# A change to a kernel

A Trainium2 kernel in raw Bass. Each change is traced through the code before it is run; then its result is given, and at the end why.

## The inputs

The reference program's inputs, by name, type and shape:

~~~text
x: float32 [32, 128, 128]
ctx_1024: float32 [32, 128, 128]
mask_BxS2_if1: int32 [32, 128]
L0_attn_W_in: float32 [128, 512]
L0_attn_conv_w: float32 [256, 1, 4]
L0_attn_conv_b: float32 [256]
L0_attn_W_x: float32 [256, 96]
L0_attn_W_dt: float32 [64, 256]
L0_attn_b_dt: float32 [256]
L0_attn_W_out: float32 [256, 128]
L0_attn_A_log: float32 [256, 16]
L0_attn_D: float32 [256]
L0_xattn_Wq: float32 [128, 128]
L0_xattn_Wk: float32 [128, 128]
L0_xattn_Wv: float32 [128, 128]
L0_xattn_Wo: float32 [128, 128]
L0_xattn_bo: float32 [128]
L0_ffn_gate_w: float32 [8, 128]
L0_ffn_w1: float32 [8, 512, 128]
L0_ffn_w2: float32 [8, 128, 512]
L0_ffn_w3: float32 [8, 512, 128]
~~~

## The kernel

This version passes the check below. Parts that the changes do not touch are left out, as marked.

~~~python
import concourse.bass as bass
from concourse import mybir
from contextlib import ExitStack
F32 = mybir.dt.float32
BF16 = mybir.dt.bfloat16
I32 = mybir.dt.int32
U32 = mybir.dt.uint32
ALU = mybir.AluOpType
ACT = mybir.ActivationFunctionType
AX = mybir.AxisListType
P = 128
B, L, D = 32, 128, 128
S = 4
G = B // S
T = S * L
DIN, NST, DTR, KCONV = 256, 16, 64, 4
H, HD = 16, 8
E, F = 8, 512
FC = F // P
STRIDE = B * L + P
NT = (2 * B * L + E * (P - 1)) // P + 1
# ... lines 22 to 29 left out
HT = 2 * L
HK = 64
def build(nc, a, out):
    ctx = ExitStack()
    with ctx:
# ... lines 35 to 41 left out
        taps = sb("taps", [P, 2, KCONV])
# ... lines 43 to 60 left out
        rope = sb("rope", [P, 4, L])
        causal = sb("causal", [P, L])
# ... lines 63 to 78 left out
        rotk = sb("rotk", [P, 2, T])
# ... lines 80 to 83 left out
        xT = sb("xT", [P, S, L])
# ... lines 85 to 111 left out
        rdenT = sb("rdenT", [P, 2, L])
        rden_wide = sb("rden_wide", [P, 2, P])
        pad = sb("pad", [P, T])
        mbias = sb("mbias", [P, S, L], BF16)
        nmax = sb("nmax", [P, 2, H])
        den = sb("den", [P, 2, H])
        prob = sb("prob", [P, 2, 4, 4, L])
        w2 = prob[:, :, :, :, :].rearrange("p a j c m -> p (a j) c m")
        pT = sb("pT", [P, 2, 4, L])
# ... lines 121 to 145 left out
        gsum = hst[:, 2, T + B * E:T + B * E + 2 * B].rearrange("p (b k) -> p b k", k=2)
        erow = sb("erow", [P, E])
        cnt = sb("cnt", [P, E])
        k128 = sb("k128", [P, B])
        full = hst[:, 2, 0:E * B].rearrange("p (a b) -> p a b", b=B)
        ntile = sb("ntile", [P, E])
        ones8 = sb("ones8", [P, E])
        cum = sb("cum", [P, E])
        jrow = sb("jrow", [P, NT + 8])
        ind = hst[:, 0, 0:(NT + 8) * E].rearrange("p (a b) -> p a b", b=E)
        jump = sb("jump", [P, E])
        wsum = hst[:, 1, 0:(NT + 8) * E].rearrange("p (a b) -> p a b", b=E)
        t_e = sb("t_e", [P, NT + 8])
        t_row = sb("t_row", [P, NT + 8])
        j128 = sb("j128", [P, NT + 8])
        table = sb("table", [P, 2, NT + 8], I32)
        free = qk[:, :, :].rearrange("p i t -> p (i t)")
        xs = free[:, 0:4 * ROW].rearrange("p (b d) -> p b d", b=4)
        xsT = free[:, 4 * ROW:4 * ROW + 2 * P].rearrange("p (b n) -> p b n", b=2)
        sl = zabs
        gg = zpos
        w13 = u
        ys = aoT[:, 0:4 * D].rearrange("p (b d) -> p b d", b=4)
        spare = sb("spare", [P, 8])
        place = sb("place", [P, 8])
        dest = sb("dest", [P, 8], I32)
        yk = [x.rearrange("p k (s d) -> p (k s) d", s=S) for x in (c_rep[:, 0:2, :], u[:, 0], u[:, 1], sres[:, 0])]
        fstats = pT[:, 1, 0, 0:2 * S * 6].rearrange("p (b s k) -> p b s k", b=2, k=6)
        fmv = pT[:, 1, 1, 0:2 * S * 2].rearrange("p (b s k) -> p b s k", b=2, k=2)
        frstd = pT[:, 1, 2, 0:2 * S].rearrange("p (b s) -> p b s", b=2)
        flnv = pT[:, 1, 3, 0:S]
        fin = (x1, x1b)
        pair_a = ctx.enter_context(nc.psum_tensor("pair_a", [P, 2, 512], F32))
        pair_b = ctx.enter_context(nc.psum_tensor("pair_b", [P, 2, 512], F32))
        y_ps = ctx.enter_context(nc.psum_tensor("y_ps", [P, 2, 512], F32))
        bank = [x[:, i] for x in (pair_a, pair_b, y_ps) for i in range(2)]
        bank += [ctx.enter_context(nc.psum_tensor(f"bank{i}", [P, 512], F32))[:, :] for i in (6, 7)]
        xg = nc.dram_tensor("xg", (E * STRIDE + P, ROW), F32, kind="Internal").ap()
        y2 = nc.dram_tensor("y2", (2 * B * L + (NT + 1) * P, D), F32, kind="Internal").ap()
        d_dram = nc.dram_tensor("d_dram", (G, DIN, T), F32, kind="Internal").ap()
# ... lines 186 to 192 stand in the diff
        pad_sb mask_sb s_ps s_neg p_sb den_sb rden_sb rden_wide_sb pT_ps pT_sb pTd_sb pv_ps rdenT_ps rdenT_sb rdenTd_sb aoT_sb wo_ps
        ln2_stat ln2_var ln2_log ln2_rstd x2_sb x2T_ps x2T_sb lg_ps lg_sb route rank_ps pos_sb row_sb scat
        tail tail_store table_sb table_link gap_sb gexp_sb gate_link
        xs_load0 xs_load1 xs_load2 xs_load3 xsT_ps xsT_sb up_ps w1_sb w3_sb silu_sb gate_sb y_ps_s y_sb place_sb dest_sb y_out0 y_out1 y_out2 y_out3
        yk_load0 yk_load1 yk_load2 yk_load3 yk_sb yk_pool_sb acc_ps f_stat f_var f_log f_rstd fin_sb fin_store0 fin_store1""".split()
        s = {n: sem(n) for n in names}
        xr = a["x"].rearrange("(g s) t d -> g t s d", s=S)
        cr = a["ctx_1024"].rearrange("(g s) t d -> g t s d", s=S)
        mr = a["mask"].rearrange("(g t) -> g t", t=T)
        outr = out.rearrange("(g s) t d -> g t s d", s=S)
        block = ctx.enter_context(nc.Block())
        W_LOADS, W_LATER = [], []
        def load(dst, src):
            W_LOADS.append((dst, src))
        def load_later(dst, src):
            W_LATER.append((dst, src))
        load(w_in[:, :], a["W_in"])
        load(taps[:, :, :], a["conv_w"])
        load(conv_b[:, :], a["conv_b"])
        load(w_x[:, :, :], a["W_x"])
        load(w_dt[0:DTR, :], a["W_dt"])
        load(b_dt[:, :], a["b_dt"])
        load_later(w_out[:, :, :], a["W_out"])
        load(a_log[:, :, :], a["A_units"])
        load(d_col[:, :], a["D"])
        for dst, n in ((wqT, "WqT"), (wqrT, "WqrT"), (wkT, "WkT"), (wkrT, "WkrT"), (wvT, "WvT"), (woT, "WoT")):
            load_later(dst[:, :], a[n])
        load_later(bo_b[:, :], a["bo"].partition_broadcast(P))
        load_later(rope[:, :, :], a["rope"])
        load_later(gate_wT[:, :], a["gate_wT"])
        NW, NL = len(W_LOADS), len(W_LATER)
        def pair(k):
            return y_ps if k == 0 else (pair_a, pair_b)[k % 2]
        def values_bank(t):
            return 6 if t == S - 1 else t % 2
        def ring(k):
            return places[k % 8]
        def by_halves(x):
            return x.rearrange("p (r i y t) -> p r y i t", r=2, i=2, y=2)
        def in_order(x):
# ... lines 233 to 242 left out
        def at(eng, name, count):
            if count > 0:
                eng.wait_ge(s[name], count)
# ... lines 246 to 250 left out
        def _(sp):
            early(sp, "fin_store0 fin_store1")
            sp.dma_start(xn[0], xr[0]).then_inc(s["x_load0"], 16)
            for dst, src in W_LOADS[::2]:
                sp.dma_start(dst, src).then_inc(s["w_load"], 16)
            sp.dma_start(xn[1], xr[1]).then_inc(s["x_load1"], 16)
            for dst, src in W_LATER:
                sp.dma_start(dst, src).then_inc(s["w_later"], 16)
            sp.dma_start(cn[:, :, :], cr[0]).then_inc(s["ctx_load"], 16)
            sp.dma_start(mask_b[:, :], mr[0].partition_broadcast(P)).then_inc(s["mask_load"], 16)
            sp.dma_start(xn[2], xr[2]).then_inc(s["x_load2"], 16)
# ... lines 262 to 291 left out
            sp.dma_start(cn[:, :, :], cr[1]).then_inc(s["ctx_load"], 16)
            for m in range(G - 1):
                at(sp, "pad_sb", m + 1)
                sp.dma_start(mask_b[:, :], mr[m + 1].partition_broadcast(P)).then_inc(s["mask_load"], 16)
# ... lines 296 to 304 left out
                if m + 2 < G:
                    at(sp, "cT_ps", m + 2)
                    sp.dma_start(cn[:, :, :], cr[m + 2]).then_inc(s["ctx_load"], 16)
# ... lines 308 to 359 left out
        def _(pool):
            g_ = nc.gpsimd
# ... lines 362 to 366 left out
            link(g_.memset(ident[:, :], 0.0))
            link(g_.affine_select(out=ident[:, :], in_=ident[:, :], compare_op=ALU.not_equal, fill=1.0, base=0,
                                  pattern=[[-1, P]], channel_multiplier=1))
            link(g_.memset(causal[:, :], 0.0))
            link(g_.affine_select(out=causal[:, :], in_=causal[:, :], compare_op=ALU.is_ge, fill=NEG, base=0,
                                  pattern=[[-1, L]], channel_multiplier=1))
            link(g_.memset(ones_b[:, :], 1.0))
            link(g_.affine_select(out=tri[:, :], in_=ones_b[:, :], compare_op=ALU.is_gt, fill=0.0, base=0,
                                  pattern=[[1, P]], channel_multiplier=-1))
            link(g_.memset(zrow[:, :], 0.0))
            link(g_.iota(zrow[:, D:D + 1], pattern=[[1, 1]], base=2 * B * L, channel_multiplier=1, allow_small_or_imprecise_dtypes=True))
            link(g_.memset(zrow[:, D + 1:D + 2], -1.0))
            link(g_.memset(eps_col[:, :], EPS))
            link(g_.memset(one_col[:, :], 1.0))
            link(g_.memset(ones8[:, :], 1.0))
            link(g_.iota(iota8[:, :], pattern=[[1, E]], base=0, channel_multiplier=0, allow_small_or_imprecise_dtypes=True))
            link(g_.iota(base[:, :], pattern=[[STRIDE, E]], base=0, channel_multiplier=0, allow_small_or_imprecise_dtypes=True))
            link(g_.iota(erow[:, :], pattern=[[STRIDE, E]], base=0, channel_multiplier=0, allow_small_or_imprecise_dtypes=True))
            link(g_.iota(x2_all[:, :, D], pattern=[[2 * L, B]], base=0, channel_multiplier=2, allow_small_or_imprecise_dtypes=True))
            link(g_.iota(k128[:, :], pattern=[[P, B]], base=0, channel_multiplier=0, allow_small_or_imprecise_dtypes=True))
            link(g_.iota(jrow[:, :], pattern=[[1, NT + 8]], base=0, channel_multiplier=0, allow_small_or_imprecise_dtypes=True))
            link(g_.memset(v_block[:, :, :, :], 0.0))
            def step_sum(m):
                at(pool, "softp", m + 1)
                g_.tensor_tensor(delta[:, :, :], zpos[:, :, :], zabs[:, :, :], ALU.add).then_inc(s["delta_sb"], 1)
            def step_times_u(m):
                at(pool, "delta_sb", m + 1)
                at(pool, "u_sb", 2 * m + 2)
                for y in range(2):
                    last = g_.tensor_tensor(in_order(du[:, :, :])[:, :, :, y, :], tokens(delta[:, :, :])[:, :, :, y, :],
                                            tokens(u[:, m % 2])[:, :, :, y, :], ALU.mult)
                last.then_inc(s["du_sb"], 1)
            def step_resets(m):
                at(pool, "du_sb", m + 1)
                for h in range(2):
                    last = g_.memset(delta[:, h, :].rearrange("p (s t) -> p s t", s=S)[:, :, 0:1], RESET)
                last.then_inc(s["delta_set"], 1)
            def diagonals(m, r):
                at(pool, "btok_sb", m + 1)
                at(pool, "bu_ps", NU * (m - 1) + NB * (r + 1))
                for t in (2 * r, 2 * r + 1):
                    last = g_.tensor_tensor(b_diag[:, t], diag64[:, :].unsqueeze(1).broadcast_to((P, NST, HK)),
                                            b_tok[:, t, :].unsqueeze(2).broadcast_to((P, NST, HK)), ALU.mult)
                last.then_inc(s["bdiag_sb"], 1)
            def times_c(m, k):
                r = k // NB
                at(pool, "h_sb", NU * m + k + 1)
# ... lines 414 to 419 stand in the diff
            def masked(g):
                at(pool, "mask_load", 16 * g + 16)
                g_.tensor_scalar(pad[:, :], mask_b[:, :], 0.0, NEG, ALU.is_equal, ALU.mult).then_inc(s["pad_sb"], 1)
            def mask_bias(g):
                at(pool, "pad_sb", g + 1)
                at(pool, "s_ps", 16 * g)
                g_.tensor_tensor(mbias[:, :, :], pad[:, :].rearrange("p (s t) -> p s t", s=S),
                                 causal[:, :].unsqueeze(1).broadcast_to((P, S, L)), ALU.add).then_inc(s["mask_sb"], 1)
            def add_k(g):
                at(pool, "rotk_sb", 2 * g + 2)
                at(pool, "k_heads_sb", 4 * g)
                g_.tensor_tensor(qk[:, 1, :], rotk[:, 0, :], rotk[:, 1, :], ALU.add).then_inc(s["k_sb"], 1)
            def add_bo(g):
                at(pool, "x1_sb", S * g + S)
                at(pool, "wo_ps", 2 * g)
                g_.tensor_tensor(x1b[:, :, :], x1[:, :, :], bo_b[:, :].unsqueeze(1).broadcast_to((P, S, D)), ALU.add).then_inc(s["x1b_sb"], 1)
            def scatter(w, which=range(2 * S)):
                at(pool, "pos_sb", w + 1)
                at(pool, "row_sb", w + 1)
                for i in which:
                    t, k = divmod(i, 2)
                    pool.indirect_dma_start(xg[:, :], bass.IndirectOffsetOnAxis(ap=pos[:, t, k:k + 1], axis=0),
                                            x2_all[:, w * S + t, :], None).then_inc(s["scat"], 16)
            pool.wait_ge(s["dve_const"], 4)
            diagonals(0, 0)
            diagonals(0, 1)
            add_k(0)
            masked(0)
            mask_bias(0)
            for m in range(G):
# ... lines 450 to 455 stand in the diff
                        if k == 8:
                            step_times_u(e)
                        if k == 9:
                            step_resets(e)
                if e is not None:
                    at(pool, "hc_last", m + 1)
                    diagonals(e, 0)
                if m >= 2:
                    scatter(m - 2, (0,))
                if e is not None:
                    diagonals(e, 1)
                if m >= 2:
                    scatter(m - 2, (1, 2, 3, 4))
                add_q(m, 1)
                if m >= 2:
                    scatter(m - 2, (5,))
                add_bo(m)
                if m >= 2:
                    scatter(m - 2, (6,))
                if e is not None:
                    add_k(e)
                if m >= 2:
                    scatter(m - 2, (7,))
                if e is not None:
                    masked(e)
                    mask_bias(e)
            scatter(G - 2)
            scatter(G - 1)
            with pool.Fori(0, NT // 8) as it:
                for b in range(8):
                    pool.wait_ge(s["y_sb"], 2 + it * 8 + b + 1)
                    plain(pool)
                    pool.indirect_dma_start(y2[:, :], bass.IndirectOffsetOnAxis(ap=dest[:, b:b + 1], axis=0),
                                            ys[:, b % 4, :], None).then_inc(s[f"y_out{b % 4}"], 16)
            def weighted(g):
                at(pool, f"yk_load{g % 4}", 16 * (g // 4) + 16)
                if not g:
                    pool.wait_ge(s["gate_link"], 9)
                rows = yk[g % 4].rearrange("p (s k) d -> p s k d", k=2)[:, 2:S, 1, :]
                g_.tensor_tensor(rows, rows, gates_all[:, g * S + 2:g * S + S, 1:2].broadcast_to((P, 2, D)), ALU.mult).then_inc(s["yk_pool_sb"], 1)
            for g in range(G):
                weighted(g)
        @block.scalar
        def _(act):
            A = nc.scalar.activation
            for dst, src in W_LOADS[1::2]:
                act.dma_start(dst, src).then_inc(s["w_load"], 16)
            act.wait_ge(s["w_load"], 16 * NW)
            act.wait_ge(s["pool_const"], 19)
            A(a_neg[:, :, :], a_log[:, :, :], ACT.Exp).then_inc(s["act_const"], 1)
            def x_in(c, b):
                at(act, "xT_ps", c + 1)
                A(xT[:, :, :], bank[b].rearrange("p (s t) -> p s t", s=S), ACT.Copy).then_inc(s["xT_sb"], 1)
            def u_silu(c, h):
                at(act, "taps_sb", 6 * c + 3 * h + 3)
                A(u[:, c % 2, h, :], u[:, c % 2, h, :], ACT.Silu, bias=conv_b[:, h:h + 1]).then_inc(s["u_sb"], 1)
            def sres_direct(c, h, b):
                at(act, "res_ps", 2 * c + h + 1)
                A(sres[:, c, h, :], bank[b], ACT.Silu).then_inc(s["sres_direct"], 1)
# ... lines 515 to 520 stand in the diff
            def silus_u(c):
                nc.scalar.preload_act_table_set("silu_and_others")
                for h in range(2):
                    u_silu(c, h)
            def silus_res(c):
                at(act, "res_sb", 2 * (c - 2) + 2)
                A(sres[:, c % 3], sres[:, c % 3], ACT.Silu).then_inc(s["sres_sb"], 1)
                nc.scalar.preload_act_table_set("natural_log_exp_and_others")
            def dtl_out(m, b):
                at(act, "dtl_ps", m + 1)
                at(act, "c_store", 64 * m)
                at(act, "btok_sb", m)
                A(dtl[0:DTR, :], bank[b][0:DTR, :], ACT.Copy).then_inc(s["dtl_sb"], 1)
            def step_parts(m, h, b):
                at(act, "delta_store", 16 * m)
                at(act, "duT_ps", 2 * m)
                at(act, "z_ps", 2 * m + h + 1)
                z = bank[b]
                A(zabs[:, h, :], z, ACT.Abs, bias=b_dt[:, h:h + 1])
                A(zpos[:, h, :], z, ACT.Relu, bias=b_dt[:, h:h + 1]).then_inc(s["z_sb"], 1)
            def step_exp(m, h):
                at(act, "z_sb", 2 * m + h + 1)
                A(zabs[:, h, :], zabs[:, h, :], ACT.Exp, scale=-1.0).then_inc(s["zexp_sb"], 1)
            def step_log(m):
                at(act, "zexp_sb", 2 * m + 2)
                A(zabs[:, :, :], zabs[:, :, :], ACT.Ln, bias=one_col[:, :]).then_inc(s["softp"], 1)
            def btok_out(m, b):
                at(act, "btok_ps", m + 1)
                at(act, "bdiag_sb", 2 * m)
                A(b_tok[:, :, :], bank[b][:, 0:S * 2 * NST].rearrange("p (s n) -> p s n", s=S)[:, :, 0:NST], ACT.Copy).then_inc(s["btok_sb"], 1)
            def c_out(m, b):
                at(act, "dtl_ps", m + 1)
                for r in range(2):
                    last = A(c_copy[:, toks[r]].rearrange("p (y i t) -> p y i t", y=2, i=2), by_halves(bank[b][DTR:DTR + 2 * NST, :])[:, r], ACT.Copy)
                last.then_inc(s["c_sb"], 1)
            def duT_out(m, r, b):
                at(act, "duT_ps", 2 * m + r + 1)
                at(act, "bu_ps", NU * (m - 1) + NB * (r + 1))
                A(du_tok[:, r].rearrange("p i c -> p (i c)"), bank[b], ACT.Copy).then_inc(s["duT_sb"], 1)
            def decay(m, k, qs):
# ... lines 561 to 563 left out
                for q in qs:
                    last = A(by_state(decays[:, k % 3, :])[:, :, q, :], delta_rep[:, b, toks[r]].rearrange("p (i t) -> p i t", i=2), ACT.Exp,
                             scale=a_neg[:, q, b:b + 1])
                if qs[-1] == NQ - 1:
                    last.then_inc(s["decay_sb"], 1)
            def ln_scale1(g, r):
                at(act, "ln1_var", 2 * g + r + 1)
                A(lnv1[:, seqs[r]], mv1[:, seqs[r], 1], ACT.Ln, bias=eps_col[:, :]).then_inc(s["ln1_log"], 1)
                at(act, "ln1_log", 2 * g + r + 1)
                A(rstd1[:, seqs[r]], lnv1[:, seqs[r]], ACT.Exp, scale=-0.5).then_inc(s["ln1_rstd"], 1)
            def ln_scale2(w):
                at(act, "ln2_var", w + 1)
                A(lnv2[:, :], mv2[:, :, 1], ACT.Ln, bias=eps_col[:, :]).then_inc(s["ln2_log"], 1)
                at(act, "ln2_log", w + 1)
                A(rstd2[:, :], lnv2[:, :], ACT.Exp, scale=-0.5).then_inc(s["ln2_rstd"], 1)
            def own_k(g, j):
                at(act, "k_sb", g + 1)
                at(act, "y_sum", 4 * g + 3)
                A(k_heads[:, j, :], qk[:, 1, :], ACT.Copy, scale=own[:, j:j + 1]).then_inc(s["k_heads_sb"], 1)
            def v_out(g):
                at(act, "v_ps", g + 1)
                at(act, "pv_ps", S * g)
                A(v_own, bank[7].rearrange("p (c j d) -> p c j d", j=4, d=HD), ACT.Copy).then_inc(s["v_sb"], 1)
            def x1_in(g, r):
                at(act, "x1T_ps", 2 * g + r + 1)
                A(x1T[:, toks[r]], bank[(7, 1)[r]][:, HT:], ACT.Copy).then_inc(s["x1T_sb"], 1)
            def exps(g, t, k):
# ... lines 591 to 595 left out
                for h in range(8 * k, 8 * k + 8):
# ... lines 597 to 600 left out
                    last = A(prob[:, t % 2, c, j, :], bank[2 + c][:, j * L:(j + 1) * L], ACT.Exp, bias=nmax[:, t % 2, h:h + 1], **mine)
                    if j == 3:
                        last.then_inc(s["p_sb"], 1)
            def pT_out(g, t, c):
# ... lines 605 to 608 left out
                A(pT_half[c // 2][:, 0], bank[6].rearrange("p (j q) -> p j q", j=4), ACT.Copy).then_inc(s["pT_sb"], 1)
            def widen(g, t):
                at(act, "rden_sb", S * g + t + 1)
                A(rden_wide[:, t % 2, :].rearrange("p (h d) -> p h d", h=H), rden[:, t % 2, :].unsqueeze(2).broadcast_to((P, H, HD)),
                  ACT.Copy).then_inc(s["rden_wide_sb"], 1)
            def rdenT_out(g, t):
                at(act, "rdenT_ps", S * g + t + 1)
                A(rdenT[:, t % 2], bank[(t + 1) % 2][:, 2 * P:3 * P], ACT.Copy).then_inc(s["rdenT_sb"], 1)
            def x2_in(w):
                at(act, "x2T_ps", w + 1)
                A(x2T[:, :], bank[7], ACT.Copy).then_inc(s["x2T_sb"], 1)
            def logits_out(w):
                at(act, "lg_ps", w + 1)
                A(lg_all[:, S * w:S * w + S, :], bank[7][:, 0:S * E].rearrange("p (s e) -> p s e", s=S), ACT.Copy).then_inc(s["lg_sb"], 1)
# ... lines 623 to 628 left out
            sres_direct(0, 0, 2)
            dtl_out(0, 1)
            c_out(0, 1)
            sres_direct(0, 1, 3)
# ... lines 633 to 644 left out
            u_silu(1, 1)
            sres_direct(1, 0, 2)
            sres_direct(1, 1, 3)
            nc.scalar.preload_act_table_set("natural_log_exp_and_others")
            duT_out(0, 0, 6)
            duT_out(0, 1, 7)
            act.wait_ge(s["dve_const"], 7)
            decay(0, 0, range(NQ))
            decay(0, 1, range(NQ))
            decay(0, 2, range(NQ))
            for m in range(G):
                w, e, c = parts(m)
                g = m
                for k in range(1, NU):
                    if k + 2 < NU:
                        decay(m, k + 2, range(NQ))
                    if w is not None:
                        if k == 4:
                            x2_in(w)
                    if c is not None and k == 4:
                        x_in(c, 6)
                    if w is not None and k == 5:
                        logits_out(w)
                    if e is not None:
                        if k == 2:
                            dtl_out(e, 5)
                            c_out(e, 5)
                    if w is not None and k == 2:
                        ln_scale2(w)
                    if e is not None:
                        if k in (3, 4):
                            step_parts(e, k - 3, 4 + k - 3)
                        if k == 5:
                            step_exp(e, 0)
                            step_exp(e, 1)
                        if k == 6:
                            step_log(e)
                        if k == 7:
                            btok_out(e, 7)
                    if c is not None:
                        if k == 7:
# ... lines 686 to 691 stand in the diff
                        v_out(g)
                    if k == 12:
                        ln_scale1(g, 0)
                if c is not None:
                    res_out(c, 1)
                    silus_u(c)
                x1_in(g, 0)
                for j in range(4):
                    own_k(g, j)
                if e is not None:
                    duT_out(e, 0, 6)
                if c is not None:
                    silus_res(c)
                exps(g, 0, 0)
                if e is not None:
                    duT_out(e, 1, 6)
                exps(g, 0, 1)
                ln_scale1(g, 1)
                for t in range(S):
                    pT_out(g, t, 0)
                    if t == S - 1:
                        if e is not None:
                            decay(e, 0, range(2))
                        widen(g, t)
                        if e is not None:
                            decay(e, 0, range(2, NQ))
                    if t + 1 < S:
                        exps(g, t + 1, 0)
                    if t == 0:
                        x1_in(g, 1)
                    pT_out(g, t, 2)
                    if t + 1 < S:
                        exps(g, t + 1, 1)
                if e is not None:
                    decay(e, 1, range(2))
                rdenT_out(g, S - 1)
                if e is not None:
                    decay(e, 1, range(2, NQ))
                    decay(e, 2, range(NQ))
                else:
# ... lines 732 to 734 left out
            def x_out(j, b):
                act.wait_ge(s["xsT_ps"], 1 + j + 1)
                A(xsT[:, b, :], bank[7][:, b * P:(b + 1) * P], ACT.Copy).then_inc(s["xsT_sb"], 1)
            def silu(j, b):
                act.wait_ge(s["up_ps"], 1 + 2 * j + 1)
                A(sl[:, b, :], bank[b], ACT.Silu).then_inc(s["silu_sb"], 1)
            def hold_w1(j, b):
                e = act.value_load(table[0:1, 0, bass.ds(j, 1)], min_val=0, max_val=E - 1)
                A(w13[:, b, 0, :], w1[:, bass.ds(e, 1), :].rearrange("p a f -> p (a f)"), ACT.Copy).then_inc(s["w1_sb"], 1)
# ... lines 744 to 764 left out
            A(gexp, gap, ACT.Exp, scale=-1.0).then_inc(s["gexp_sb"], 1)
            def weighted(g):
# ... lines 767 to 769 left out
                for k in range(2):
                    for t in range(S - 2 * k):
                        last = A(yk[g % 4][:, 2 * t + k, :], yk[g % 4][:, 2 * t + k, :], ACT.Copy, scale=gates_all[:, g * S + t, k:k + 1])
                    last.then_inc(s["yk_sb"], 1)
            def ln_scale3(g):
                at(act, "f_var", g + 1)
                at(act, "fin_sb", S * (g - 1))
                A(flnv, fmv[:, g % 2, :, 1], ACT.Ln, bias=eps_col[:, :]).then_inc(s["f_log"], 1)
                at(act, "f_log", g + 1)
                A(frstd[:, g % 2, :], flnv, ACT.Exp, scale=-0.5).then_inc(s["f_rstd"], 1)
# ... lines 780 to 786 left out
        def _(dve):
# ... lines 788 to 792 left out
            v_.tensor_reduce(out=hot[:, :], in_=ident[:, :].rearrange("p (h d) -> p h d", h=H), axis=AX.X, op=ALU.add).then_inc(s["dve_const"], 1)
            v_.tensor_reduce(out=sum32[:, :], in_=ident[:, :].rearrange("p (r j) -> p j r", r=4), axis=AX.X, op=ALU.add).then_inc(s["dve_const"], 1)
            v_.tensor_reduce(out=diag64[:, :], in_=ident[:, :].rearrange("p (r j) -> p j r", r=2), axis=AX.X, op=ALU.add).then_inc(s["dve_const"], 1)
            dve.wait_ge(s["dve_const"], 4)
            v_.tensor_reduce(out=own[:, :], in_=hot[:, :].rearrange("p (c j) -> p j c", c=4), axis=AX.X, op=ALU.add).then_inc(s["dve_const"], 1)
            dve.wait_ge(s["w_load"], 16 * NW)
            def taps_in(c, h, b, ks):
                at(dve, "conv_sb", 2 * c + h + 1)
                for k in ks:
                    d = KCONV - 1 - k
                    at(dve, "taps_sb", 6 * c + 3 * h + d - 1)
                    o = u[:, c % 2, h, :].rearrange("p (s t) -> p s t", s=S)[:, :, d:]
                    v_.scalar_tensor_tensor(o, bank[b].rearrange("p (s t) -> p s t", s=S)[:, :, 0:L - d], taps[:, h, k:k + 1], o,
                                            ALU.mult, ALU.add).then_inc(s["taps_sb"], 1)
            taps_in(0, 0, 0, (2, 1, 0))
            taps_in(0, 1, 1, (2, 1, 0))
# ... lines 809 to 814 left out
            def first_step_size():
                at(dve, "softp", 1)
                TT(delta[:, :, :], zpos[:, :, :], zabs[:, :, :], ALU.add).then_inc(s["delta_sb"], 1)
# ... lines 818 to 825 left out
            def states(m, k):
# ... lines 827 to 835 left out
                v_.tensor_tensor_scan(ring(k), decays[:, k % 3, :], pair(k)[:, :, :].rearrange("p i c -> p (i c)"), 0.0, ALU.mult, ALU.add).then_inc(s["h_sb"], 1)
# ... lines 837 to 845 left out
            def rope_k(g, i, b):
                at(dve, "k_ps", 2 * g + i + 1)
                at(dve, "k_sb", g)
                TT(rotk[:, i, :].rearrange("p (s t) -> p s t", s=S), bank[b].rearrange("p (s t) -> p s t", s=S),
                   rope[:, 2 + i, :].unsqueeze(1).broadcast_to((P, S, L)), ALU.mult).then_inc(s["rotk_sb"], 1)
# ... lines 851 to 872 left out
            def rope_q(g, r):
                at(dve, "q_ps", 4 * g + 2 * r + 2)
                for i in range(2):
                    TT(rotq[:, i, toks[r]].rearrange("p (s t) -> p s t", s=2), bank[(7, 1)[r]][:, i * HT:(i + 1) * HT].rearrange("p (s t) -> p s t", s=2),
                       rope[:, i, :].unsqueeze(1).broadcast_to((P, 2, L)), ALU.mult).then_inc(s["rotq_sb"], 1)
            def add_q(g, r):
                at(dve, "rotq_sb", 4 * g + 2 * r + 2)
                TT(qk[:, 0, toks[r]], rotq[:, 0, toks[r]], rotq[:, 1, toks[r]], ALU.add).then_inc(s["q_sb"], 1)
# ... lines 881 to 885 left out
            def sums_of_exps(g, t):
                at(dve, "p_sb", 16 * g + 4 * t + 2)
                at(dve, "rden_sb", S * g + t - 1)
                v_.tensor_reduce(out=den[:, t % 2, 0:H // 2], in_=prob[:, t % 2, 0:2].rearrange("p c j m -> p (c j) m"), axis=AX.X,
                                 op=ALU.add).then_inc(s["den_sb"], 1)
# ... lines 891 to 903 left out
            def normed(g, t):
# ... lines 905 to 911 left out
                TT(aoT[:, t * L:(t + 1) * L], bank[values_bank(t)][:, 0:L], rdenT[:, t % 2], ALU.mult).then_inc(s["aoT_sb"], 1)
# ... lines 913 to 949 left out
            def ranked(w):
                rk = bank[1][:, 3 * P:3 * P + (S + 1) * E].rearrange("p (s e) -> p s e", e=E)
                at(dve, "rank_ps", w + 1)
                step(w, 5, TT(rank[:, :, :], rk[:, 0:S, :], base[:, :].unsqueeze(1).broadcast_to((P, S, E)), ALU.add))
                at(dve, "route", LINKS * w + 5)
                step(w, 6, TT(base[:, :], base[:, :], rk[:, S, :], ALU.add))
            def spots(w):
                b = slice(w * S, w * S + S)
                at(dve, "route", LINKS * w + 6)
                step(w, 7, TT(prk[:, :, :, :], rank[:, :, :].unsqueeze(2).broadcast_to((P, S, 2, E)), oh_all[:, b, :, :], ALU.mult))
            def spot_sum(w):
                at(dve, "route", LINKS * w + 7)
                step(w, 8, v_.tensor_reduce(out=posf[:, :, :], in_=prk[:, :, :, :], axis=AX.X, op=ALU.add))
            def spots_out(w):
                at(dve, "route", LINKS * w + 8)
                at(dve, "scat", w * 2 * S * 16)
                v_.tensor_copy(pos[:, :, :], posf[:, :, :]).then_inc(s["pos_sb"], 1)
            first_step_size()
            taps_in(1, 0, 7, (2, 1, 0))
            taps_in(1, 1, 6, (2, 1, 0))
            at(dve, "w_later", 16 * NL)
            c_in(0, 0)
            rope_k(0, 0, 0)
            rope_k(0, 1, 1)
            states(0, 0)
            states(0, 1)
            for m in range(G):
                w, e, c = parts(m)
                g = m
                if w is not None:
                    normed(w, S - 1)
                for k in range(2, NU):
                    states(m, k)
                    if w is not None:
                        if k == 2:
                            second_stats(w)
                            second_spread(w)
                        if k == 3:
                            second_norm(w)
                    if c is not None and k == 8:
                        taps_in(c, 0, 6, (2, 1, 0))
# ... lines 991 to 999 stand in the diff
                    if k == 13:
                        first_norm(g, 0)
                rope_q(g, 0)
                add_q(g, 0)
                last_times_c(g)
                maxima(g, 0, 0)
                gated(g, 1)
                maxima(g, 0, 1)
                first_stats(g, 1)
                first_spread(g, 1)
                if e is not None:
                    c_in(e, 0)
                if w is not None:
                    best(w)
                for t in range(S):
                    if t == S - 1 and w is not None:
                        ranked(w)
                        normed(g, t - 1)
                    if t + 1 < S:
                        maxima(g, t + 1, 0)
                    if t == 0:
                        first_norm(g, 1)
                        pT_out(g, t, 1)
                        if w is not None:
                            which(w)
                        if e is not None:
                            rope_k(e, 0, 0)
                    inverses(g, t)
                    if t + 1 < S:
                        widen(g, t)
                    if t and not (t == S - 1 and w is not None):
                        normed(g, t - 1)
                    if t:
                        pT_out(g, t, 1)
                    if t == 1 and w is not None:
                        cast(w)
                        mark(w)
                    if t + 1 < S:
                        maxima(g, t + 1, 1)
# ... lines 1039 to 1076 left out
            tlink(v_.tensor_reduce(out=ntile[:, :], in_=full[:, :, :], axis=AX.X, op=ALU.add))
            tlink(v_.tensor_tensor_scan(cum[:, :], ones8[:, :], ntile[:, :], 0.0, ALU.mult, ALU.add))
            tlink(TT(ind[:, :, :], jrow[:, :].unsqueeze(2).broadcast_to((P, N2, E)), cum[:, :].unsqueeze(1).broadcast_to((P, N2, E)), ALU.is_ge))
            tlink(v_.tensor_reduce(out=t_e[:, :], in_=ind[:, :, :], axis=AX.X, op=ALU.add))
            tlink(v_.tensor_scalar(jump[:, :], ntile[:, :], float(-P), float(STRIDE), ALU.mult, ALU.add))
            tlink(TT(wsum[:, :, :], ind[:, :, :], jump[:, :].unsqueeze(1).broadcast_to((P, N2, E)), ALU.mult))
            tlink(v_.tensor_reduce(out=t_row[:, :], in_=wsum[:, :, :], axis=AX.X, op=ALU.add))
            tlink(v_.tensor_scalar(j128[:, :], jrow[:, :], float(P), None, ALU.mult))
            tlink(TT(t_row[:, :], t_row[:, :], j128[:, :], ALU.add))
# ... lines 1086 to 1096 left out
            def destinations(j, load, turn, slot):
# ... lines 1098 to 1100 left out
                v_.scalar_tensor_tensor(place[:, slot:slot + 1], second, t_e[:, bass.ds(j, 1)], xs[:, load, D:D + 1],
                                        ALU.is_equal, ALU.add).then_inc(s["place_sb"], 1)
                dve.wait_ge(s["place_sb"], j + 1)
                TT(dest[:, slot:slot + 1], spare[:, slot:slot + 1], place[:, slot:slot + 1], ALU.add).then_inc(s["dest_sb"], 1)
# ... lines 1105 to 1156 left out
            v_.tensor_reduce(out=gsum[:, :, :], in_=gexp, axis=AX.X, op=ALU.add).then_inc(s["gate_link"], 1)
            dve.wait_ge(s["gate_link"], 8)
            v_.reciprocal(gates_all[:, :, :], gsum[:, :, :]).then_inc(s["gate_link"], 1)
            dve.wait_ge(s["gate_link"], 9)
            def last_stats(g):
                at(dve, "acc_ps", g + 1)
                for t in range(S):
                    end = v_.bn_stats(fstats[:, g % 2, t, :], bank[g % 4][:, t * D:(t + 1) * D])
                end.then_inc(s["f_stat"], 1)
                at(dve, "f_stat", g + 1)
                for t in range(S):
                    end = v_.bn_aggr(fmv[:, g % 2, t, :], fstats[:, g % 2, t, :])
                end.then_inc(s["f_var"], 1)
            def last_norm(g):
                at(dve, "f_rstd", g + 1)
                at(dve, f"fin_store{g % 2}", 16 + g // 2 * 16)
                for t in range(S):
                    v_.tensor_scalar(fin[g % 2][:, t, :], bank[g % 4][:, t * D:(t + 1) * D], fmv[:, g % 2, t, 0:1], frstd[:, g % 2, t:t + 1],
                                     ALU.subtract, ALU.mult).then_inc(s["fin_sb"], 1)
            for g in range(G):
                last_stats(g)
                if g:
                    last_norm(g - 1)
            last_norm(G - 1)
        @block.tensor
        def _(pe):
            MM = nc.tensor.matmul
            TR = nc.tensor.transpose
            early(pe, "xsT_ps up_ps")
            pe.wait_ge(s["pool_const"], 2)
            def x_t(c, b):
                at(pe, f"x_load{c % 3}", 16 * (c // 3) + 16)
                if c == 2:
                    at(pe, "duT_sb", 2)
                elif c > 2:
                    at(pe, "x2_sb", S * (c - 2))
                for t in range(S):
                    last = TR(bank[b][:, t * L:(t + 1) * L], xn[c % 3][:, t, :], ident[:, :])
                last.then_inc(s["xT_ps"], 1)
            def conv(c, h, b):
                at(pe, "xT_sb", c + 1)
                if h and c >= 2:
                    at(pe, "taps_sb", 6 * c + 3)
# ... lines 1200 to 1206 stand in the diff
            def low_steps(m, b):
                at(pe, "u_sb", 2 * m + 2)
                if m:
                    at(pe, "h_sb", NU * (m - 1) + 1)
                for h in range(2):
                    last = MM(bank[b][0:DTR + 2 * NST, :], w_x[:, h, :], u[:, m % 2, h, :], start=(h == 0), stop=(h == 1))
                last.then_inc(s["dtl_ps"], 1)
            def step(m, h, b):
                at(pe, "dtl_sb", m + 1)
                at(pe, "c_sb", m + 1)
                if m and not h:
                    at(pe, "h_sb", NU * (m - 1) + 1)
                MM(bank[b], w_dt[0:DTR, h * P:(h + 1) * P], dtl[0:DTR, :], start=True, stop=True).then_inc(s["z_ps"], 1)
            def b_columns(m, b):
                at(pe, "c_sb", m + 1)
                if m:
                    at(pe, "lg_sb", m - 1)
                if m == 1:
                    at(pe, "duT_sb", 2)
                for t in range(S):
                    last = TR(bank[b][:, t * 2 * NST:(t + 1) * 2 * NST], c_copy[:, t * P:(t + 1) * P], ident[DTR:DTR + 2 * NST, DTR:DTR + 2 * NST])
                last.then_inc(s["btok_ps"], 1)
            def du_t(m, r, b):
                at(pe, "du_sb", m + 1)
                if m + 1 < G and m:
                    at(pe, "res_sb", 2 * (m - 1) + 2)
                elif m:
                    at(pe, "x2_sb", S * (m - 1))
                else:
                    at(pe, "u_sb", 4)
                if m and r:
                    at(pe, "duT_sb", 2 * m + 1)
                for y in range(2):
                    for h in range(2):
                        last = TR(bank[b][:, (2 * y + h) * P:(2 * y + h + 1) * P], du[:, h, (2 * r + y) * P:(2 * r + y + 1) * P], ident[:, :])
                last.then_inc(s["duT_ps"], 1)
            def entries(m, k):
                r, b = divmod(k, NB)
                if k > 2:
                    at(pe, "h_sb", NU * m + k - 1)
                elif not m:
                    at(pe, ("z_sb", "sres_direct", "rotk_sb")[k], (2, 4, 2)[k])
# ... lines 1249 to 1282 left out
            def c_t(g, b):
                at(pe, "ctx_load", 16 * g + 16)
# ... lines 1285 to 1288 left out
                for t in range(S):
                    last = TR(bank[b][:, t * L:(t + 1) * L], cn[:, t, :], ident[:, :])
# ... lines 1291 to 1298 left out
            def values(g):
# ... lines 1300 to 1302 left out
                for t in range(S):
                    last = MM(bank[7][:, t * D:(t + 1) * D], cT[:, t * L:(t + 1) * L], wvT[:, :], start=True, stop=True)
# ... lines 1305 to 1312 left out
            def first_out(g, r):
                at(pe, "yg_sb", 2 * g + r + 1)
                for h in range(2):
                    for i in range(2):
                        last = MM(bank[(7, 1)[r]][:, i * D:(i + 1) * D], sres[:, g % 3, h, (2 * r + i) * L:(2 * r + i + 1) * L], w_out[:, h, :],
# ... lines 1318 to 1322 left out
            def x1_t(g, r):
                at(pe, "x1_sb", S * g + 2 * r + 2)
                for t in range(2 * r, 2 * r + 2):
                    last = TR(bank[(7, 1)[r]][:, t % 2 * L + HT:(t % 2 + 1) * L + HT], x1[:, t, :], ident[:, :])
# ... lines 1327 to 1331 left out
            def scores(g, t, k):
# ... lines 1333 to 1338 left out
                for c in (2 * k, 2 * k + 1):
# ... lines 1340 to 1342 left out
                    MM(o, identb[:, :], mbias[:, t, :].unsqueeze(1).broadcast_to((P, 4, L)), start=True, stop=False)
# ... lines 1344 to 1346 left out
                for c in (2 * k, 2 * k + 1):
                    o = bank[2 + c].rearrange("p (j m) -> p j m", j=4)
                    r = slice(32 * c, 32 * c + 32)
                    MM(o, qk[r, 0, t * L:(t + 1) * L], k_heads[r, :, t * L:(t + 1) * L], start=False, stop=True).then_inc(s["s_ps"], 1)
            def head_t(g, t, c):
# ... lines 1352 to 1358 left out
                for j in range(4):
                    last = TR(bank[6 + c % 2][:, j * L:(j + 1) * L], prob[:, t % 2, c, j, :], ident[:, :])
# ... lines 1361 to 1368 left out
            def heads_v(g, t):
# ... lines 1370 to 1376 left out
                for j in range(4):
                    for c in range(4):
                        last = MM(bank[values_bank(t)][32 * c:32 * c + 32, 0:L], v_block[:, t, 4 * c + j, :], pT_half[c // 2][:, c % 2, j, :],
                                  start=(j == 0), stop=(j == 3), skip_group_check=True)
                last.then_inc(s["pv_ps"], 1)
            def second_out(g, ts):
# ... lines 1383 to 1387 left out
                for t in ts:
                    last = MM(b[:, t * D:(t + 1) * D], aoT[:, t * L:(t + 1) * L], woT[:, :], start=False, stop=True, skip_group_check=True)
                last.then_inc(s["wo_ps"], 1)
            def x2_t(w):
                at(pe, "x2_sb", S * w + S)
                for t in range(S):
                    last = TR(bank[7][:, t * L:(t + 1) * L], x2_all[:, w * S + t, 0:D], ident[:, :])
                last.then_inc(s["x2T_ps"], 1)
            def logits(w):
                at(pe, "x2T_sb", w + 1)
                for t in range(S):
                    last = MM(bank[7][:, t * E:(t + 1) * E], x2T[:, t * L:(t + 1) * L], gate_wT[:, :], start=True, stop=True)
# ... lines 1400 to 1425 left out
            at(pe, "sres_direct", 2)
# ... lines 1427 to 1589 left out
def kernel(**inputs):
# ... lines 1591 to 1600 left out
    ang = (np.arange(L, dtype=np.float32)[:, None] * theta[None, :]).astype(np.float32)
# ... lines 1602 to 1604 left out
    scale = np.float32(1.0 / np.sqrt(np.float32(HD)))
    rope = np.stack([cos * scale, sin * scale, cos, sin], axis=1).astype(np.float32)
# ... lines 1607 to 1619 left out
    o = nc.dram_tensor("out_0", (B, L, D), mb.dt.float32, kind="ExternalOutput").ap()
# ... lines 1621 to 1623 left out
~~~

## The check

Each version is built for the chip and then run in the instruction-level simulator with its race detector on. The run must end, and the outputs must be finite and agree with the reference within bounds. A version can fail by a data race, a semaphore race, a deadlock, NaN or inf, wrong values, a read of memory that it has not written, or a refusal by the build. The simulator fills memory that was never written with NaN and refuses most reads of bytes that still belong to an earlier tile. The race detector takes semaphore waits and drains, with what follows from them, as order. Queue order serves between TensorE's matmuls and transposes, except in the row-tile case below; on another engine it does not order a compute instruction's write after an earlier compute instruction's read, whatever the distance. It also counts as data races, when nothing orders them, two engines on one PSUM bank and 32-partition quadrant, reads included; two matmuls from different row tiles of one tiling mode into one bank and quadrant; and two Pool instructions in which different Q7 cores both read or both write the same 16 partitions, the cores being counted from each operand's start partition. A wait on an engine's compute instruction covers its earlier compute instructions. Most reads of SBUF or PSUM bytes last written under another tensor's name are refused, padding included.

## Change 1, to the kernel above

~~~diff
--- before.py
+++ after.py
@@ -186,7 +186,7 @@
         c_dram = nc.dram_tensor("c_dram", (G, NST, T), F32, kind="Internal").ap()
         y2r = y2[0:2 * B * L, :].rearrange("(g s t k) d -> g t s (k d)", s=S, t=L, k=2)
         names = """passed w_load w_later w13_load w2_load pool_const dve_const act_const
-        x_load0 x_load1 x_load2 ctx_load mask_load xT_ps xT_sb conv_ps conv_sb taps_sb res_ps res_sb u_sb sres_sb sres_direct
+        x_load0 x_load1 x_load2 ctx_load mask_load xT_ps xT_sb conv_ps conv_sb conv_raw_sb taps_sb res_ps res_sb u_sb sres_sb sres_direct
         dtl_ps dtl_sb z_ps z_sb zexp_sb softp delta_sb du_sb delta_set c_sb btok_ps btok_sb duT_ps duT_sb bdiag_sb
         c_store delta_store c_load0 c_load1 delta_load0 delta_load1 decay_sb bu_ps h_sb hc_sb hc_last y_sum yg_sb o_ps
         ln1_stat ln1_var ln1_log ln1_rstd x1_sb x1b_sb x1T_ps x1T_sb cT_ps cT_sb k_ps rotk_sb k_sb k_heads_sb v_ps v_sb q_ps rotq_sb q_sb
@@ -414,6 +414,12 @@
                 at(pool, f"c_load{r}", 64 * m + 64)
                 g_.tensor_tensor(by_state(ring(k)), by_state(ring(k)),
                                  c_rep[:, :, toks[r]].rearrange("p q (i t) -> p i q t", i=2), ALU.mult).then_inc(s["hc_sb"], 1)
+            def taps_later(c):
+                for i in range(2):
+                    at(pool, "conv_raw_sb", 2 * (c - 2) + i + 1)
+                    at(pool, "taps_sb", 6 * c + 4 + i)
+                    o = u[:, c % 2, 1, :].rearrange("p (s t) -> p s t", s=S)[:, :, 2 + i:]
+                    g_.tensor_tensor(o, o, rotk[:, i, :].rearrange("p (s t) -> p s t", s=S)[:, :, 0:L - 2 - i], ALU.add).then_inc(s["taps_sb"], 1)
             def add_q(g, r):
                 at(pool, "rotq_sb", 4 * g + 2 * r + 2)
                 g_.tensor_tensor(qk[:, 0, toks[r]], rotq[:, 0, toks[r]], rotq[:, 1, toks[r]], ALU.add).then_inc(s["q_sb"], 1)
@@ -450,6 +456,8 @@
                 w, e, c = parts(m)
                 for k in range(NU - 1):
                     times_c(m, k)
+                    if c is not None and k == 10:
+                        taps_later(c)
                     if e is not None:
                         if k == 7:
                             step_sum(e)
@@ -515,6 +523,11 @@
             def conv_out(c, h, b=6):
                 at(act, "conv_ps", 2 * c + h + 1)
                 A(u[:, c % 2, h, :], bank[b], ACT.Copy, scale=taps[:, h, KCONV - 1:KCONV]).then_inc(s["conv_sb"], 1)
+            def later_taps(c):
+                at(act, "conv_ps", 2 * c + 2)
+                at(act, "k_sb", c - 1)
+                for i in range(2):
+                    A(rotk[:, i, :], bank[6], ACT.Copy, scale=taps[:, 1, 1 - i:2 - i]).then_inc(s["conv_raw_sb"], 1)
             def res_out(c, h):
                 at(act, "res_ps", 2 * c + h + 1)
                 A(sres[:, c % 3, h, :], bank[6], ACT.Copy).then_inc(s["res_sb"], 1)
@@ -686,6 +699,7 @@
                             conv_out(c, 0)
                         if k == 10:
                             conv_out(c, 1)
+                            later_taps(c)
                         if k == 12:
                             res_out(c, 0)
                     if k == 9:
@@ -991,9 +1005,7 @@
                     if k == 10:
                         gated(g, 0)
                         if c is not None:
-                            taps_in(c, 1, 6, (2, 1))
-                    if c is not None and k == 11:
-                        taps_in(c, 1, 6, (0,))
+                            taps_in(c, 1, 6, (2,))
                     if k == 12:
                         first_stats(g, 0)
                         first_spread(g, 0)
@@ -1200,7 +1212,8 @@
                 MM(bank[b], w_in[:, h * P:(h + 1) * P], xT[:, :, :].rearrange("p s t -> p (s t)"), start=True, stop=True).then_inc(s["conv_ps"], 1)
             def res(c, h, b):
                 if c >= 2:
-                    at(pe, "taps_sb", 6 * c + 6)
+                    at(pe, "taps_sb", 6 * c + 4)
+                    at(pe, "conv_raw_sb", 2 * (c - 2) + 2)
                     at(pe, "res_sb", 2 * (c - 2) + h)
                 MM(bank[b].rearrange("p (s t) -> p s t", s=S), w_in[:, DIN + h * P:DIN + (h + 1) * P], xT[:, :, :],
                    start=True, stop=True).then_inc(s["res_ps"], 1)
~~~

### Trace

1. The hunks, in order.
 - Names: one new semaphore, `conv_raw_sb`.
 - Pool `taps_later(c)`: two adds of `rotk[:, i]` into the h = 1 half of `u[:, c % 2]`, shifted by 2 + i, each raising `taps_sb`.
 - Pool loop: `taps_later(c)` is called after `times_c(m, 10)`.
 - ACT `later_taps(c)`: two scaled copies of `bank[6]` into `rotk[:, 0]` and `rotk[:, 1]`, each raising `conv_raw_sb`.
 - ACT loop: `later_taps(c)` directly follows `conv_out(c, 1)` at k = 10.
 - DVE loop: `taps_in(c, 1, 6, (2, 1))` and `(0,)` become `taps_in(c, 1, 6, (2,))`.
 - PE `res`: the wait on `taps_sb` drops from 6c+6 to 6c+4, and a wait on `conv_raw_sb` is added.

2. Arithmetic. The old loop uses d = KCONV - 1 - k, so k = 1 has shift 2 and k = 0 has shift 3. The new code takes `taps[:, 1, 1 - i:2 - i]`. For i = 0 that is tap 1 with `[:, :, 2:]` and source `0:126`. For i = 1 it is tap 0 with `[:, :, 3:]` and source `0:125`. The reshape by sequence keeps the shift from crossing sequences. The products and sums match the old ones.

3. Legality. The Pool operands `u` and `rotk` are both SBUF, so the PSUM ban on GpSimd is respected. ACT reads a PSUM bank and writes fp32 SBUF, with a `[P, 1]` scale. `rotk[:, i, :]` is 512 wide, as is the bank. `rotk` is written by ACT under its own name before Pool reads it, through `at(pool, "conv_raw_sb", 2 * (c - 2) + i + 1)`. No unwritten bytes are read.

4. Counts on `taps_sb`, with two incrementing engines. For c = 2, h = 0 takes it from 12 to 15. DVE k = 2 waits for 15 and makes 16. Pool i = 0 waits for 16 and makes 17; i = 1 waits for 17 and makes 18. `u_silu(2, 1)` waits for 6·2+3+3 = 18. The first DVE tap of c = 3 waits for 6·3+0+0 = 18, so DVE cannot add its increment before Pool has finished. The same chain holds for a middle chunk, c = 4 (24 to 30), and for the last, c = 7 (42 to 48). Each value has one possible producer, so no semaphore race arises here. `conv_raw_sb` is raised by ACT alone: 2 after c = 2, 12 after c = 7.

5. `u` writes. Pool's first add waits for DVE's tap at 6c+4, which itself waited for `conv_sb`. The second add overlaps the first and waits for 6c+5. This is read-after-write through semaphores, so Pool core order is not relied upon.

6. Can ACT overwrite `rotk` while `add_k` still reads it? The indices `c - 2` and `c - 1` fit c = m + 2 in iteration m, though `parts` is left out. `at(act, "k_sb", c - 1)` is then m + 1, the completion of `add_k(m)`, which read both halves after DVE's `rope_k(m)`. For m = 0 the prologue's `add_k(0)` supplies the 1. The write is ordered.

7. Can DVE's next `rope_k(m + 1)` overwrite `rotk` while `taps_later` still reads? Its own waits are `k_ps` and `k_sb`, which do not name the Pool adds. Earlier in DVE's queue, however, `rope_q(g, 0)` waits for `q_ps`. The queries are projected from `x1T`, written by ACT's `x1_in(g, 0)`, which stands after `silus_u(c)`, and that waits for `taps_sb` 6c+6. The query matmul's own wait on `x1T_sb` lies in omitted lines. A real dependency on that data has to be present, but the link is not printed. No fault is shown here.

8. Deadlock. ACT's new wait needs `add_k(m)` from the end of Pool's previous iteration; `own_k(g, 0)` needed the same value later in this iteration. Pool's new wait needs ACT at k = 10 and DVE at k = 10. DVE there needs `decay(m, 10)`, issued at ACT k = 8, and products that Pool gave earlier. PE's `res` now waits for DVE's first tap and ACT's copies. Nothing printed waits back on Pool's adds before they can run.

9. `bank[6]` from the writer's side. `conv(c, 1)` fills it. Readers are now `conv_out(c, 1)` on ACT, two copies in `later_taps` on ACT, and one tap on DVE. The overwriting `res(c, 0, b)` waits for `taps_sb` 6c+4 (DVE read done) and `conv_raw_sb` 2(c-2)+2 (both ACT copies done). Pool does not need the bank, so lowering 6c+6 to 6c+4 is sound. This side closes.

10. `bank[6]` between the readers. Does anything keep DVE's tap apart from ACT's raw copies? DVE executes `at(dve, "conv_sb", 2 * c + h + 1)`, for c = 2 the value 6, then `at(dve, "taps_sb", 6 * c + 3 * h + d - 1)`, the value 15. It then reads `bank[b]` with b = 6 over all 128 partitions. `conv_sb` 6 is raised by `conv_out(2, 1)`. ACT next runs `later_taps(2)`, whose waits are `conv_ps` 6 and `k_sb` 1; both are independent of DVE's tap. It reads `bank[6]` twice, also over 128 partitions.

11. Test of step 10 in each direction. DVE after ACT would need a wait on `conv_raw_sb` or on a later ACT event; `taps_in` has neither. Preceding it on DVE are `states(m, 10)` and `gated(g, 0)`. The former needs the decay of step 10, two trips before ACT's copies. The body of `gated` is omitted, but it concerns the first half of the scan output for chunk g, not these copies. ACT after DVE would need a wait on `taps_sb` 6c+4 before the copies; `later_taps` has none. The `conv_sb` increment releases DVE at the very point where ACT goes on to its next reads. Formerly ACT's only read of this convolution result was `conv_out`, finished at `conv_sb`, so the DVE taps had it to themselves.

12. Do two reads matter? The Trainium skill's PSUM page says that two engines on one bank and quadrant at once raise a collision, reads against reads included, measured for a ScalarE read with a VectorE read, with mostly wrong data returned. The check counts exactly this pair as a data race when unordered. All four quadrants overlap, for each c from 2 to 7.

13. Weighing. The arithmetic, the `taps_sb` hand-over and the reuse of `rotk` hold or show no fault. The unordered ScalarE and VectorE reads of bank 6 do not depend on unlucky timing for a detector that works by order, and they occur first in iteration m = 0. The forecast is a data race, of the PSUM bank conflict kind, between `later_taps(2)` and `taps_in(2, 1, 6, (2,))`.

Verdict before the run: it fails with a data race (chance of passing: 4 in 100).

### Result

The version failed with a data race.

~~~text
PsumBankConflict: PSUM bank conflict (core 0): DVE READ(bank6) and the earlier Activation READ(bank6) both use PSUM bank 6, partitions 0-31, and nothing orders them: the earlier instruction is Activation instruction #101 and engine DVE is only synchronized with Activation instructions through #99.
Prior Instruction I-1931 : ACT Activation out=[dt.float32@rotk_set+512:[[1024, 128], [1, 512]]] in=[dt.float32@bank6_set:[[512, 128], [1, 512]], 0, dt.float32@taps_set+4:[[8, 128], [1, 1]], 0] func=ActivationFunctionType.Copy  update:S[conv_raw_sb]++1
Current Instruction I-4579 : DVE TensorScalarPtr wait:S[taps_sb]>=15 out=[dt.float32@u_set+513:[[2048, 128], [128, 4], [1, 127]]] in=[dt.float32@bank6_set:[[512, 128], [128, 4], [1, 127]], dt.float32@taps_set+6:[[8, 128], [1, 1]], dt.float32@u_set+513:[[2048, 128], [128, 4], [1, 127]]] op0=AluOpType.mult reverse0=False op1=AluOpType.add reverse1=False apply_transpose=False is_tensor_scalar_addr=False is_scalar_tensor_tensor=True is_tensor_tensor_scan=False negate_second_output=False  update:S[taps_sb]++1
~~~

## Trying a fix

Steps 10 and 11 found this fault: Activation #101, raising `conv_raw_sb`, and the DVE tap waiting for `taps_sb` 15 both read bank 6, with DVE ordered only through #99. A DVE wait for both `later_taps` copies is needed; it adds no wait to ACT.

~~~diff
--- before.py
+++ after.py
@@ -1006,4 +1006,5 @@
                         gated(g, 0)
                         if c is not None:
+                            at(dve, "conv_raw_sb", 2 * (c - 2) + 2)
                             taps_in(c, 1, 6, (2,))
                     if k == 12:
~~~

For c = 2 to 7 DVE waits for 2 to 12, the completion of both raw copies, so its read follows every ACT read of bank 6. ACT needs only `conv_ps` and the earlier `k_sb`, neither of which appears to need this tap, so no cycle is expected. A fault hidden behind the first, in the reuse of `rotk` by `rope_k` or in a left-out wait, remains the main risk; printed dependencies suggest that it is ordered. Chance of passing: 87 in 100.

The patched version passed the check.

The run confirms that the wait orders the tap after both copies and does not deadlock in the simulator; the patched version was not run on a chip. The patch cures the fault and keeps the whole split. It gives up only DVE's freedom to pass that point before the copies end. The DVE wait is not the only possible order, though the try called it needed: an ACT wait for `taps_sb` 6c+4 before `later_taps` would put DVE's read before both copies. No run tested that.

## Why change 1 failed

The deciding rule stands in the check and in the Trainium skill's PSUM page: a ScalarE read and a VectorE read of one bank and quadrant collide. Before the change, `conv_out` was ACT's only read of that convolution result, so the `conv_sb` wait in `taps_in` covered it.

That page measured `PSUM_COLLISION` and mostly wrong data for overlapping reads, so a chip would be harmed when they overlap; this kernel was not run there.

The trace in hindsight. Steps 10 and 11 decided it, and they hold; step 12 supplied the rule, and it holds too.

Step 6 rested on `parts`, which is left out. Step 7 relied on an unprinted link from `x1T` to the queries, and step 11 passed over the body of `gated`. The doubt in step 7, whether `rope_k` can overwrite `rotk` under the Pool adds, is settled for the simulator: the patched version keeps those adds and passes. The same pass shows no deadlock there from the new waits of step 8, with the DVE wait added to them. The trace named no second fault.

To carry over. When work on a PSUM bank is split between ScalarE and VectorE, check that every pair of their accesses to one bank and 32-partition quadrant is ordered one way or the other, even if both only read. A semaphore raised by one engine's access does not cover that engine's later accesses: either the other engine waits for those too, or they wait for the other engine.
